# A change to a kernel

A Trainium2 kernel in raw Bass. Each change is traced through the code before it is run; then its result is given, and at the end why.

## The inputs

The reference program's inputs, by name, type and shape:

~~~text
x: float32 [1250, 512]
src: int32 [41250]
dst: int32 [41250]
edge_weight1: float32 [41250, 1]
L0_gnn_eps: float32 [4]
L0_gnn_We: float32 [4, 1, 512]
L0_gnn_be: float32 [4, 512]
L0_gnn_W1: float32 [4, 512, 512]
L0_gnn_b1: float32 [4, 512]
L0_gnn_gamma: float32 [4, 512]
L0_gnn_beta: float32 [4, 512]
L0_gnn_W2: float32 [4, 512, 512]
L0_gnn_b2: float32 [4, 512]
L0_ffn_ln_g: float32 [512]
L0_ffn_ln_b: float32 [512]
L0_ffn_Wq: float32 [512, 512]
L0_ffn_Wk: float32 [512, 512]
L0_ffn_Wv: float32 [512, 512]
L0_ffn_Wo: float32 [512, 512]
L0_ffn_qn_g: float32 [64]
L0_ffn_kn_g: float32 [64]
L0_ffn_gate_W: float32 [512, 8]
L0_ffn_gate_b: float32 [8]
L0_ffn_W1: float32 [8, 512, 256]
L0_ffn_b1: float32 [8, 256]
L0_ffn_W2: float32 [8, 256, 512]
L0_ffn_b2: float32 [8, 512]
L1_gnn_wc: float32 [512, 512]
L1_gnn_wn: float32 [512, 512]
L1_gnn_bias: float32 [512]
L1_ffn_Wa: float32 [3, 160, 160]
L1_ffn_ba: float32 [3, 160]
L1_ffn_Ws: float32 [3, 160, 160]
L1_ffn_bs: float32 [3, 160]
~~~

## The kernel

This version passes the check below. Parts that the changes do not touch are left out, as marked.

~~~python
from contextlib import ExitStack
import concourse.bass as bass
from concourse import mybir
F32 = mybir.dt.float32
BF16 = mybir.dt.bfloat16
I32 = mybir.dt.int32
I16 = mybir.dt.int16
ALU = mybir.AluOpType
ACT = mybir.ActivationFunctionType
AX = mybir.AxisListType
ds = bass.ds
N = 1250
D = 512
E = 41250
P = 128
NP = 125
NB = N // NP
KC = D // P
EP, EC = NP, E // NP
# ... lines 20 to 31 stand in the diff
        self.engine, self.semaphore, self.done = engine, semaphore, 0
    def mark(self, instruction):
        self.done = self.done + 1
        instruction.then_inc(self.semaphore, 1)
    def wait(self):
        self.engine.wait_ge(self.semaphore, self.done)
    def step(self, instruction):
        self.mark(instruction)
        self.wait()
class Kernel:
    def __init__(self, nc, ctx, a, out):
        self.nc, self.ctx, self.a, self.out = nc, ctx, a, out
        self.ident = self.sbuf("identity", [P, P], F32)
        self.x = self.sbuf("x_nodes", [NP, NB, D], F32)
        self.xn = self.sbuf("x_normed", [NP, NB, D], F32)
    def sbuf(self, name, shape, dt, ctx=None):
        return (ctx or self.ctx).enter_context(self.nc.sbuf_tensor(name, shape, dt))
    def psum(self, name, shape, dt, ctx):
        return ctx.enter_context(self.nc.psum_tensor(name, shape, dt))
    def sem(self, name, ctx=None):
        return (ctx or self.ctx).enter_context(self.nc.semaphore(name))
def rows(ap):
    return ap.rearrange("(b p) n -> p b n", p=NP)
def bcast(ap, n, parts=P):
    return ap.rearrange("(a n) -> a n", a=1).broadcast_to([parts, n])
def norm_rows(nc, vec, act, chain, root_ready, root_done, x, y, stats, mv, rstd, turn):
# ... lines 58 to 65 left out
    vec.sem_inc(root_ready, 1)
# ... lines 67 to 72 left out
def edge_tables(k, ctx):
    nc, a = k.nc, k.a
    with ExitStack() as c:
# ... lines 76 to 83 left out
        before = k.sbuf("before", [EP, P], F32, c)
# ... lines 85 to 97 left out
        shift = k.sbuf("shift", [P, NB + 1], F32, c)
# ... lines 99 to 110 left out
        x_loaded = k.sem("x_loaded", c)
        dst_loaded = k.sem("dst_loaded", c)
        consts = k.sem("consts", c)
        pads_set = k.sem("pads_set", c)
        copied = k.sem("copied", c)
        counted = k.sem("counted", c)
        totalled = k.sem("totalled", c)
        planned = k.sem("planned", c)
        next_loaded, in_order = k.sem("next_loaded", c), k.sem("in_order", c)
        checked, ranked = k.sem("order_checked", c), k.sem("ranked", c)
        slot_set, scatter, scattered = k.sem("slot_set", c), k.sem("scatter", c), k.sem("scattered", c)
        tabled = k.sem("tabled", c)
        root_ready = k.sem("root_ready", c)
        root_done = k.sem("root_done", c)
        steps = k.sem("edge_steps", c)
        rank_steps = k.sem("rank_steps", c)
        edges = k.edges
        with nc.Block() as block:
            @block.sync
            def _(sp):
# ... lines 131 to 139 left out
                sp.dma_start(next_i[:], edges[1, EC:EC + E].rearrange("(p c) -> p c", p=EP)[:, 0:1],
                             allow_slow_non_contiguous=True).then_inc(next_loaded, 16)
                sp.wait_ge(planned, 1)
                sp.wait_ge(in_order, 1)
                with sp.Fori(0, NG) as g:
                    off = sp.value_load(off_i[0:1, ds(g, 1)], min_val=0, max_val=E)
                    sp.dma_start(table[:, :, ds(g * TPG, TPG)],
                                 edges[:, ds(off, GE)].rearrange("a (p j) -> p a j", j=TPG)).then_inc(tabled, 16)
            @block.gpsimd
            def _(gp):
                ch = Chain(gp, consts)
                gp.iota(pad[:], [[0, GE]], base=0, channel_multiplier=2 * N).then_inc(pads_set, 1)
                ch.mark(gp.memset(ones[:], 1.0))
                ch.step(gp.memset(k.ident[:], 0.0))
                ch.mark(gp.affine_select(out=k.ident[:], in_=k.ident[:], compare_op=ALU.not_equal, fill=1.0,
                                         base=0, pattern=[[-1, P]], channel_multiplier=1))
                ch.mark(gp.memset(one_row[:], 1.0))
                ch.step(gp.memset(before[:], 0.0))
                ch.mark(gp.affine_select(out=before[:], in_=before[:], compare_op=ALU.is_ge, fill=1.0,
                                         base=0, pattern=[[-1, P]], channel_multiplier=1))
# ... lines 160 to 165 left out
                with gp.If(flag > 0):
                    gp.wait_ge(ranked, 1)
                    gp.wait_ge(copied, 64)
                    with gp.Fori(0, EC) as e:
# ... lines 170 to 174 left out
                        gp.sem_inc(scatter, 1)
# ... lines 176 to 181 left out
                        gp.sem_inc(scatter, 1)
                gp.sem_inc(in_order, 1)
# ... lines 184 to 194 left out
            def _(vec):
# ... lines 196 to 206 left out
                vec.sem_inc(counted, 1)
# ... lines 208 to 210 left out
                vec.sem_inc(checked, 1)
# ... lines 212 to 229 left out
                vec.sem_inc(planned, 1)
                ch.step(vec.tensor_scalar(k.block_d[:], block_f[:], float(D), None, ALU.mult))
                ch.step(vec.tensor_scalar(k.block_n[:], block_f[:], float(NW), None, ALU.mult))
                flag = vec.value_load(disorder[0:1, 0:1], min_val=0, max_val=E)
                with vec.If(flag > 0):
# ... lines 235 to 239 left out
                    for b in range(NB):
                        rs.mark(vec.tensor_scalar(at_least[:], dst_f[:, 0:EC], float(NP * b), None, ALU.is_ge))
                        rs.step(vec.tensor_scalar(mask[:], dst_f[:, 0:EC], float(NP * b + NP), None, ALU.is_lt))
                        rs.step(vec.tensor_tensor(mask[:], mask[:], at_least[:], ALU.mult))
                        rs.step(vec.tensor_tensor_scan(rank[:], one_row[:], mask[:], 0.0, ALU.mult, ALU.add))
                        rs.step(vec.scalar_tensor_tensor(rank[:], rank[:], prior[:, b:b + 1], mask[:], ALU.add,
                                                         ALU.mult))
                        rs.step(vec.tensor_tensor(place[:], place[:], rank[:], ALU.add))
                    for n in range(3):
                        rs.step(vec.tensor_scalar(place_i[:, n, :], place[:], float(n * (E + GE) - 1), None, ALU.add))
                    vec.sem_inc(ranked, 1)
                vec.wait_ge(x_loaded, 16)
                norm_rows(nc, vec, None, ch, root_ready, root_done, k.x, k.xn, stats, mv, rstd, 1)
                vec.wait_ge(tabled, 16 * NG)
                ch.mark(vec.tensor_copy(k.src_i[:], table[:, 0, :]))
                ch.mark(vec.tensor_copy(k.src_f[:], table[:, 0, :]))
                ch.mark(vec.tensor_copy(k.weight[:], table[:, 2, :].bitcast(F32)))
                ch.step(vec.tensor_copy(k.dst_rel[:], table[:, 1, :]))
                for j in range(TPG):
# ... lines 259 to 336 stand in the diff
                                gp.indirect_dma_start(
                                    out=rowsb[:, s, :], out_offset=None, in_=k.node_table[:, :],
                                    in_offset=bass.IndirectOffsetOnAxis(ap=idx[:, h, j:j + 1], axis=0),
                                ).then_inc(gathered[s], 16)
            @block.vector
# ... lines 342 to 386 stand in the diff
                            vec.tensor_copy(uT[:, kc, b0 * NP:(b0 + nb) * NP], tr_ps[0][:, 0:nb * NP]
                                            ).then_inc(turned[0], 1)
                    for ci, (b0, nb) in enumerate(COLS):
# ... lines 390 to 396 stand in the diff
                        vec.bn_aggr(mv[:, m, :], stats[:, m, :, :].rearrange("p c s -> p (c s)")).then_inc(vsteps, 1)
                    vec.wait_ge(vsteps, base + NTR + KC)
                    vec.tensor_scalar(scale[:], mv[:, :, 1], LN_EPS, None, ALU.add).then_inc(vsteps, 1)
                    vec.wait_ge(vsteps, base + NTR + KC + 1)
                    vec.sem_inc(stat_root, 1)
# ... lines 402 to 407 stand in the diff
                    vec.wait_ge(vsteps, base + NTR + KC + 4)
# ... lines 409 to 434 stand in the diff
                            act.activation(hT[:, m, b0 * NP:(b0 + nb) * NP], mm_ps[m][:, 0:nb * NP], ACT.Identity,
                                           bias=cols[:, 0, m:m + 1]).then_inc(evac1, 1)
# ... lines 437 to 466 stand in the diff
                        for i in range(nb):
                            mm = pe.transpose(tr_ps[n % 2][:, i * NP:(i + 1) * NP],
                                              agg[:, b0 + i, kc * P:(kc + 1) * P], k.ident[0:NP, 0:NP])
                        mm.then_inc(transposed, 1)
                    pe.wait_ge(w1_loaded, 16 * (l + 1))
                    for half in turned:
                        pe.wait_ge(half, (l + 1) * (NTR // 2))
                    for ci, (b0, nb) in enumerate(COLS):
                        for m in range(KC):
                            if ci:
                                pe.wait_ge(evac1, l * NTR + (ci - 1) * KC + m + 1)
                            for kc in range(KC):
                                mm = pe.matmul(mm_ps[m][:, 0:nb * NP], w1[:, kc, m * P:(m + 1) * P],
                                               uT[:, kc, b0 * NP:(b0 + nb) * NP], start=(kc == 0),
# ... lines 481 to 488 stand in the diff
                            mm = pe.matmul(mm_ps[b % 4][0:NP, :], hT[:, kc, b * NP:(b + 1) * NP], w2[:, kc, :],
                                           start=(kc == 0), stop=(kc == KC - 1))
                        mm.then_inc(mm2, 1)
HEADS, DH = 8, 64
# ... lines 493 to 499 stand in the diff
        if n >= 2:
            engine.wait_ge(free[n % 2], n // 2)
        for i in range(nb):
            last = engine.transpose(tr_ps[n % 2][:, i * NP:(i + 1) * NP], src[:, b0 + i, kc * P:(kc + 1) * P],
                                    ident[0:NP, 0:NP])
        last.then_inc(ready, 1)
def turned_out(engine, copy, parity, tr_ps, dst, free, ready):
    for n, (c, kc) in enumerate(TURNS):
        if n % 2 == parity:
            b0, nb = COLS[c]
            engine.wait_ge(ready, n + 1)
            copy(dst[:, kc, b0 * NP:(b0 + nb) * NP], tr_ps[parity][:, 0:nb * NP]).then_inc(free[parity], 1)
def weights(ap):
    return ap.rearrange("(c p) n -> p c n", p=P)
def project_qkv(k, a_ctx):
    nc, a = k.nc, k.a
    with ExitStack() as c:
        hx = k.sbuf("hx", [NP, NB, D], F32, c)
        hxT = k.sbuf("hxT", [P, KC, N], F32, c)
        w = k.sbuf("qkv_w", [P, 3, KC, D], F32, c)
        ln_g = k.sbuf("ln_g", [P, D], F32, c)
        ln_b = k.sbuf("ln_b", [P, D], F32, c)
# ... lines 522 to 525 left out
        square = k.sbuf("square", [NP, 2, D], F32, c)
        normed = k.sbuf("head_normed", [NP, 2, D], F32, c)
        sq_sum = k.sbuf("sq_sum", [NP, 2, HEADS], F32, c)
        tr_ps = [k.psum(f"qtr_ps{i}", [P, BANK], F32, c) for i in range(2)]
        mm_ps = [k.psum(f"qmm_ps{i}", [P, BANK], F32, c) for i in range(3)]
        S = lambda name: k.sem(name, c)
# ... lines 532 to 537 left out
        ITEMS = [(i, b) for i in range(2) for b in range(NB)]
        with nc.Block() as block:
            @block.sync
            def _(sp):
                sp.dma_start(ln_g[:], bcast(a["L0_ffn_ln_g"], D)).then_inc(ln_loaded, 16)
                sp.dma_start(ln_b[:], bcast(a["L0_ffn_ln_b"], D)).then_inc(ln_loaded, 16)
# ... lines 544 to 550 left out
            def _(vec):
# ... lines 552 to 561 left out
                for n in range(len(ITEMS) + 1):
                    if n < len(ITEMS):
# ... lines 564 to 570 left out
                        vec.sem_inc(summed, 1)
                    if n >= 1:
# ... lines 573 to 577 left out
                        vec.tensor_tensor(normed[:, m % 2, :].rearrange("p (h d) -> p h d", d=DH),
                                          mm_ps[m % 3][0:NP, :].rearrange("p (h d) -> p h d", d=DH),
                                          sq_sum[:, m % 2, :].unsqueeze(2).broadcast_to([NP, HEADS, DH]),
                                          ALU.mult).then_inc(scaled, 1)
                vec.wait_ge(scaled, len(ITEMS))
            @block.scalar
            def _(act):
# ... lines 585 to 588 left out
                for n in range(len(ITEMS) + 2):
                    if n < len(ITEMS):
# ... lines 591 to 593 left out
                        act.activation(square[:, n % 2, :], mm_ps[n % 3][0:NP, :], ACT.Square).then_inc(squared, 1)
                        act.wait_ge(summed, n + 1)
                        act.activation(sq_sum[:, n % 2, :], sq_sum[:, n % 2, :], ACT.Sqrt).then_inc(rooted, 1)
                    if n >= 2:
                        i, b = ITEMS[n - 2]
                        act.wait_ge(qk_turned, n - 1)
                        act.activation((k.qT, k.kT)[i][:, :, b * NP:(b + 1) * NP],
                                       tr_ps[n % 2][:, 0:KC * NP].rearrange("p (c n) -> p c n", c=KC), ACT.Copy,
                                       scale=gains[:, i:i + 1]).then_inc(stored, 1)
                for b in range(NB):
                    act.wait_ge(v_ready, b + 1)
                    act.activation(k.v[:, b, :], mm_ps[(len(ITEMS) + b) % 3][0:NP, :], ACT.Copy).then_inc(v_stored, 1)
            @block.tensor
            def _(pe):
                pe.wait_ge(hx_ready, NB)
                turn_rows(pe, tr_ps, hx, k.ident, free, ready)
                for half in free:
                    pe.wait_ge(half, len(TURNS) // 2)
# ... lines 612 to 637 left out
def attend(k, a_ctx):
# ... lines 639 to 641 left out
    NCELL = len(CELLS)
# ... lines 643 to 645 left out
    with ExitStack() as c:
# ... lines 647 to 657 left out
        S = lambda name: k.sem(name, c)
# ... lines 659 to 663 left out
        VS = 3
# ... lines 665 to 667 left out
        with nc.Block() as block:
            @block.gpsimd
            def _(gp):
# ... lines 671 to 674 left out
                with gp.Fori(0, PAIRS) as pr:
                    gp.wait_ge(pair_free, pr + 1)
                    gp.tensor_copy(qp[:], k.qT[:].rearrange("p c n -> p (c n)")[:, ds(pr * N, N)]).then_inc(staged[0], 1)
                    gp.tensor_copy(kp[:], k.kT[:].rearrange("p c n -> p (c n)")[:, ds(pr * N, N)]).then_inc(staged[1], 1)
                    gp.tensor_copy(vp[:], k.v[:, :, ds(pr * P, P)]).then_inc(staged[2], 1)
            @block.tensor
            def _(pe):
                pe.sem_inc(pair_free, 1)
                pe.sem_inc(out_done, 1)
                with pe.Fori(0, PAIRS) as pr:
# ... lines 685 to 697 left out
                    for n, (hh, i) in enumerate(CELLS):
# ... lines 699 to 701 left out
                        for j, (t0, nt) in enumerate(TS[n]):
                            m = TCOUNT[n] + j
                            half = m % 2
                            if m >= 2:
                                pe.wait_ge(evac[half], pr * PER[half] + evac_count(m - 1, half))
# ... lines 707 to 719 left out
                    pe.sem_inc(pair_free, 1)
# ... lines 721 to 730 left out
            def _(vec):
                with vec.Fori(0, PAIRS) as pr:
                    def soft(n):
                        hh, i = CELLS[n]
                        base = (pr * NCELL + n) * VS
# ... lines 736 to 738 left out
                        vec.wait_ge(steps, base + 1)
                        vec.tensor_reduce(peak[:, n % 2:n % 2 + 1], s_ps[n % 2][0:NP, 0:(i + 1) * NP], AX.X,
                                          ALU.max, negate=True).then_inc(steps, 1)
                        vec.wait_ge(steps, base + 2)
                        vec.tensor_scalar(peak[:, n % 2:n % 2 + 1], peak[:, n % 2:n % 2 + 1], float(DH) ** 0.5,
                                          None, ALU.mult).then_inc(peaked, 1)
                        vec.wait_ge(peaked, pr * NCELL + n + 1)
                        vec.sem_inc(steps, 1)
                    vec.wait_ge(mask_set, 2)
                    soft(0)
                    for n, (hh, i) in enumerate(CELLS):
# ... lines 750 to 757 left out
                        vec.tensor_scalar(o, o_ps[0:NP, (n % 2) * DH:(n % 2 + 1) * DH], mass[:, n % 2:n % 2 + 1], None,
                                          ALU.mult).then_inc(out_done, 1)
            @block.scalar
            def _(act):
                with act.Fori(0, PAIRS) as pr:
                    def expo(n):
# ... lines 764 to 768 left out
                        act.activation(prob[:, n % 2, 0:(i + 1) * NP], s_ps[n % 2][0:NP, 0:(i + 1) * NP], ACT.Exp,
                                       bias=peak[:, n % 2:n % 2 + 1], scale=float(DH) ** 0.5,
# ... lines 771 to 776 left out
def mixture(k, a_ctx):
    nc, a = k.nc, k.a
    NCH = len(COLS)
    HID = NCH * FC
    with ExitStack() as c:
# ... lines 782 to 786 left out
        b2 = k.sbuf("moe_b2", [EXPERTS, D], F32, c)
# ... lines 788 to 795 left out
        tr_ps = [k.psum(f"mtr_ps{i}", [P, BANK], F32, c) for i in range(2)]
        mm_ps = [k.psum(f"mmm_ps{i}", [P, BANK], F32, c) for i in range(2)]
        out_ps = [k.psum(f"out_ps{i}", [P, BANK], F32, c) for i in range(3)]
        gate_ps = k.psum("gate_ps", [P, BANK], F32, c)
        S = lambda name: k.sem(name, c)
# ... lines 801 to 807 left out
        with nc.Block() as block:
            @block.sync
            def _(sp):
                sp.dma_start(wo[:], weights(a["L0_ffn_Wo"])).then_inc(wo_loaded, 16)
                sp.dma_start(gw[:], weights(a["L0_ffn_gate_W"])).then_inc(gate_loaded, 16)
                sp.dma_start(gb[:], bcast(a["L0_ffn_gate_b"], EXPERTS)).then_inc(gate_loaded, 16)
                sp.dma_start(b2[:], a["L0_ffn_b2"]).then_inc(gate_loaded, 16)
                sp.dma_start(b1[:], a["L0_ffn_b1"].rearrange("e (c p) -> p e c", p=P),
                             allow_slow_non_contiguous=True).then_inc(gate_loaded, 16)
                with sp.Fori(0, EXPERTS // 2) as q:
                    for h in range(2):
                        sp.wait_ge(expert_free, 2 * q + h + 1)
                        sp.dma_start(w1[:, h], a["L0_ffn_W1"].rearrange("e (c p) n -> p (e c) n", p=P)
                                     [:, ds((2 * q + h) * KC, KC), :]).then_inc(expert_loaded[h], 16)
                        sp.dma_start(w2[:, h], a["L0_ffn_W2"].rearrange("e (c p) n -> p (e c) n", p=P)
                                     [:, ds((2 * q + h) * FC, FC), :]).then_inc(expert_loaded[h], 16)
            @block.tensor
            def _(pe):
# ... lines 826 to 830 left out
                for n, (ci, m) in enumerate(TURNS):
                    b0, nb = COLS[ci]
# ... lines 833 to 845 left out
                def hidden(q, h):
                    pe.wait_ge(expert_loaded[h], 32 * (q + 1))
                    for j in range(HID):
                        ci, m = divmod(j, FC)
                        b0, nb = COLS[ci]
# ... lines 851 to 887 left out
            def _(act):
                turned_out(act, lambda o, i: act.activation(o, i, ACT.Copy), 1, tr_ps, oT, free, ready)
                for n, (ci, m) in enumerate(TURNS):
                    b0, nb = COLS[ci]
# ... lines 892 to 900 left out
                with act.Fori(0, EXPERTS // 2) as q:
                    for h in range(2):
# ... lines 903 to 906 left out
                        for j in range(HID):
                            ci, m = divmod(j, FC)
                            b0, nb = COLS[ci]
# ... lines 910 to 941 left out
def neighbour_mean(k, a_ctx):
# ... lines 943 to 945 left out
    with ExitStack() as c:
        pairs = k.sbuf("pair_counts", [NP, NB, NW], F32, c)
        beta = k.sbuf("beta", [NP, NB, D], F32, c)
        with ExitStack() as c1:
# ... lines 950 to 952 left out
            bias = k.sbuf("gnn_bias", [P, D], F32, c1)
# ... lines 954 to 956 left out
            tr_ps = [k.psum(f"ntr_ps{i}", [P, BANK], F32, c1) for i in range(2)]
            mm_ps = [k.psum(f"nmm_ps{i}", [P, BANK], F32, c1) for i in range(4)]
            S = lambda name: k.sem(name, c1)
# ... lines 960 to 962 left out
            with nc.Block() as block:
# ... lines 964 to 982 left out
                def _(act):
# ... lines 984 to 986 left out
                    for b in range(NB):
                        act.wait_ge(beta_ready, b + 1)
                        act.activation(beta[:, b, :], mm_ps[b % 2][0:NP, :], ACT.Copy).then_inc(beta_set, 1)
                @block.tensor
                def _(pe):
                    pe.wait_ge(steps, 3 * NB + 2)
                    turn_rows(pe, tr_ps, k.xn, k.ident, free, ready)
                    for half in free:
                        pe.wait_ge(half, len(TURNS) // 2)
# ... lines 996 to 1004 left out
        with ExitStack() as c2:
# ... lines 1006 to 1009 left out
            S = lambda name: k.sem(name, c2)
            iota_set, cleared = S("iota_set"), S("pairs_cleared")
            hots, slot_free, counted, bank_free = S("pair_hots"), S("pair_slot_free"), S("pair_counted"), S("pair_bank_free")
            with nc.Block() as block:
# ... lines 1014 to 1018 left out
                def _(pe):
                    pe.sem_inc(slot_free, SL)
                    with pe.Fori(0, NG // 2) as q:
                        for h in range(2):
                            pe.wait_ge(bank_free, 2 * q + h + 1)
                            for j in range(TPG):
# ... lines 1025 to 1030 left out
                                last.then_inc(slot_free, 1)
                            pe.wait_ge(slot_free, SL + q * SL + (h + 1) * TPG)
                            pe.sem_inc(counted, 1)
                @block.vector
                def _(vec):
                    vec.memset(pairs[:], 0.0).then_inc(cleared, 1)
                    vec.wait_ge(cleared, 1)
                    vec.sem_inc(bank_free, 2)
                    vec.wait_ge(iota_set, 1)
                    def tiles(q, h):
                        for j in range(TPG):
                            s = h * TPG + j
                            t = q * SL + s
                            vec.wait_ge(slot_free, q * SL + s + 1)
                            vec.tensor_scalar(hot_d[:, s, :], k.iota_dst[:], k.dst_rel[:, ds(t, 1)], None,
                                              ALU.is_equal).then_inc(hots, 1)
                            vec.tensor_scalar(hot_s[:, s, :], iota_s[:], k.src_f[:, ds(t, 1)], None,
                                              ALU.is_equal).then_inc(hots, 1)
                    def add(g, bank):
                        at = vec.value_load(k.block_n[0:1, ds(g, 1)], min_val=0, max_val=(NB - 1) * NW)
                        vec.wait_ge(counted, g + 1)
                        vec.wait_ge(bank_free, g + 2)
                        into = pairs[:].rearrange("p b n -> p (b n)")[:, ds(at, NW)].rearrange("p (c n) -> p c n", c=3)
                        vec.tensor_tensor(into, pair_ps[bank][0:NP, :].rearrange("p (c n) -> p c n", c=3)[:, :, 0:NWC],
                                          into, ALU.add).then_inc(bank_free, 1)
# ... lines 1056 to 1064 left out
                    vec.wait_ge(bank_free, NG + 2)
        with ExitStack() as c3:
            ones = k.sbuf("ones_col", [P, 2], F32, c3)
            inv = k.sbuf("inv_count", [NP, NB], F32, c3)
            sum_ps = [k.psum(f"mean_ps{i}", [P, BANK], F32, c3) for i in range(2)]
            cnt_ps = [k.psum(f"cnt_ps{i}", [P, BANK], F32, c3) for i in range(2)]
            S = lambda name: k.sem(name, c3)
            ones_set, summed, meaned, steps = S("ones_set"), S("mean_summed"), S("mean_in"), S("steps6")
            with nc.Block() as block:
# ... lines 1074 to 1089 left out
                def _(vec):
                    ch = Chain(vec, steps)
                    for b in range(NB):
                        vec.wait_ge(summed, b + 1)
                        ch.step(vec.reciprocal(inv[:, b:b + 1], cnt_ps[b % 2][0:NP, 0:1]))
                        vec.scalar_tensor_tensor(k.x[:, b, :], sum_ps[b % 2][0:NP, :], inv[:, b:b + 1], k.x[:, b, :],
                                                 ALU.mult, ALU.add).then_inc(meaned, 1)
                    vec.wait_ge(meaned, NB)
MARK_AX, OP_ADD, OP_SUB = 0, 1, 2
ALU_LO, NIBBLE = 16, 16
# ... lines 1100 to 1105 left out
def nibble_unit(k, a_ctx):
    nc, a = k.nc, k.a
    FEATS = 4
    NCH = len(COLS)
    ITEMS = [(pipe, pos, ci) for pipe in range(2) for pos in range(2) for ci in range(NCH)]
    with ExitStack() as c:
# ... lines 1112 to 1125 left out
        b2 = k.sbuf("pipe_b2", [P, 2, 2], F32, c)
# ... lines 1127 to 1133 left out
        tr_ps = [k.psum(f"gtr_ps{i}", [P, BANK], F32, c) for i in range(2)]
# ... lines 1135 to 1137 left out
        S = lambda name: k.sem(name, c)
# ... lines 1139 to 1144 left out
        with nc.Block() as block:
            @block.sync
            def _(sp):
                for i, p in enumerate(("a", "s")):
# ... lines 1149 to 1155 left out
                    for layer in range(2):
                        sp.dma_start(b01[:, i, layer, :], bb[layer].rearrange("(c p) -> p c", p=GH),
                                     allow_slow_non_contiguous=True).then_inc(loaded, 16)
                    sp.dma_start(b2[:, i, :], bcast(bb[2, RESULT:CARRY_OUT + 1], 2)).then_inc(loaded, 16)
# ... lines 1160 to 1169 left out
            def _(pe):
# ... lines 1171 to 1183 left out
                def layer1(n):
                    pipe, pos, ci = ITEMS[n]
                    b0, nb = COLS[ci]
                    for m in range(2):
                        if n >= 1:
                            pe.wait_ge(h1_set, 2 * (n - 1) + m + 1)
                        pe.matmul(l1_ps[m][0:GH, 0:nb * NP], w0[:, pipe, m * GH:(m + 1) * GH],
                                  featT[:, pos, b0 * NP:(b0 + nb) * NP], start=True, stop=True).then_inc(l1_ready, 1)
                layer1(0)
                for n, (pipe, pos, ci) in enumerate(ITEMS):
                    b0, nb = COLS[ci]
# ... lines 1195 to 1211 left out
            def _(act):
# ... lines 1213 to 1215 left out
                for n in range(2 * NCH):
                    pos, ci = divmod(n, NCH)
                    b0, nb = COLS[ci]
# ... lines 1219 to 1221 left out
                for n, (pipe, pos, ci) in enumerate(ITEMS):
                    nb = COLS[ci][1]
                    for m in range(2):
# ... lines 1225 to 1227 left out
                        act.activation(h1[:, n % 2, m, 0:nb * NP], l1_ps[m][0:GH, 0:nb * NP], ACT.Relu,
                                       bias=b01[:, pipe, 0, m:m + 1]).then_inc(h1_set, 1)
            @block.vector
            def _(vec):
# ... lines 1232 to 1247 left out
                vec.sem_inc(feat_set, 1)
# ... lines 1249 to 1269 left out
                for pipe, on_p in enumerate((add_on, sub_on)):
                    for pos in range(2):
                        ch.mark(vec.tensor_tensor(y[:, :, pipe, pos, :], y[:, :, pipe, pos, :],
                                                  on_p.unsqueeze(2).broadcast_to([NP, NB, 2]), ALU.mult))
# ... lines 1274 to 1279 left out
                hot = win[:, :, 0:2 * NIBBLE]
                for pos in range(2):
                    ch.mark(vec.tensor_tensor(hot[:, :, pos * NIBBLE:(pos + 1) * NIBBLE],
                                              rise[0:NP, :].unsqueeze(1).broadcast_to([NP, NB, NIBBLE]),
                                              pick[:, :, pos, 0].unsqueeze(2).broadcast_to([NP, NB, NIBBLE]),
                                              ALU.is_equal))
                ch.mark(vec.tensor_scalar(some[:, :, 0], pick[:, :, 1, 1], 0.5, None, ALU.is_gt))
                ch.wait()
                ch.mark(vec.tensor_tensor(hot, hot, on.unsqueeze(2).broadcast_to([NP, NB, 2 * NIBBLE]), ALU.mult))
                ch.step(vec.tensor_tensor(some[:, :, 0], some[:, :, 0], on, ALU.mult))
                out_cols = k.xn[:, :, OUTPUT_LO:OUTPUT_LO + 2 * NIBBLE]
                ch.mark(vec.scalar_tensor_tensor(out_cols, hot, 2.0, out_cols, ALU.mult, ALU.add))
                ch.step(vec.tensor_tensor(k.xn[:, :, CARRY], k.xn[:, :, CARRY], some[:, :, 0], ALU.add))
                ch.step(vec.tensor_tensor(k.x[:], k.x[:], k.xn[:], ALU.add))
                vec.sem_inc(final, 1)
def program(nc, a, out):
    with ExitStack() as ctx:
        k = Kernel(nc, ctx, a, out)
        k.edges = nc.dram_tensor("edge_list", (3, E + GE), I32, kind="Internal").ap()
        k.node_table = nc.dram_tensor("node_table", (N, D), F32, kind="Internal").ap()
        k.block_d = k.sbuf("block_d", [P, NG], I32)
        k.block_n = k.sbuf("block_n", [P, NG], I32)
# ... lines 1302 to 1307 stand in the diff
        gine_layers(k, ctx)
        k.xo = k.xn
        with ExitStack() as c:
            k.qT = k.sbuf("qT", [P, PAIRS, N], F32, c)
            k.kT = k.sbuf("kT", [P, PAIRS, N], F32, c)
            k.v = k.sbuf("v_nodes", [NP, NB, D], F32, c)
            project_qkv(k, c)
            attend(k, c)
        mixture(k, ctx)
        neighbour_mean(k, ctx)
        nibble_unit(k, ctx)
def kernel(**inputs):
    import numpy as np
    import concourse.bacc as bacc
    from concourse.bass_utils import run_bass_kernel_spmd as run
    nc = bacc.Bacc("TRN2", target_bir_lowering=False, num_devices=1)
    arrays, args = {}, {}
    for name, value in inputs.items():
        v = np.ascontiguousarray(value)
        if name == "edge_weight1":
            v = v.reshape(-1)
# ... lines 1329 to 1335 stand in the diff
    r = run(nc, [arrays], core_ids=[0])
    return r.results[0]["out_x"]
~~~

## The check

Each version is built for the chip and then run in the instruction-level simulator with its race detector on. The run must end, and the outputs must be finite and agree with the reference within bounds. A version can fail by a data race, a semaphore race, a deadlock, NaN or inf, wrong values, a read of memory that it has not written, or a refusal by the build. The simulator fills memory that was never written with NaN and refuses most reads of bytes that still belong to an earlier tile.

## Change 1, to the kernel above

~~~diff
--- before.py
+++ after.py
@@ -20,12 +20,13 @@
 TPG = 4
 GE = TPG * P
 NG = -(-(E + NB * (GE - 1)) // GE)
-NG += NG % 2
+NG += -NG % 6
 T = NG * TPG
 L = 4
 LN_EPS = 1e-5
 BANK = 512
 COLS = [(0, 4), (4, 4), (8, 2)]
+TURNS = [(c, kc) for c in range(len(COLS)) for kc in range(KC)]
 NW = 1251
 class Chain:
     def __init__(self, engine, semaphore):
@@ -259,78 +260,87 @@
                     v = k.dst_rel[:].rearrange("p (g j) -> p g j", j=TPG)[:, :, j]
                     ch.mark(vec.scalar_tensor_tensor(v, block_f[:], -float(NP), v, ALU.mult, ALU.add))
                 ch.wait()
+                ch.step(vec.tensor_scalar(k.dst_neg[:], k.dst_rel[:], -1.0, None, ALU.mult))
 def gine_layers(k, ctx):
     nc, a = k.nc, k.a
-    SLOTS = 2 * TPG
+    GPL = 3
+    SLOTS = GPL * TPG
+    ROUNDS = NG // GPL
+    assert NG % GPL == 0
     with ExitStack() as c:
         agg = k.sbuf("agg", [NP, NB, D], F32, c)
         uT = k.sbuf("uT", [P, KC, N], F32, c)
         hT = k.sbuf("hT", [P, KC, N], F32, c)
-        xe = k.sbuf("xe", [NP, NB, D], F32, c)
+        xe = k.sbuf("xe", [NP, 2, D], F32, c)
         w1 = k.sbuf("gine_w1", [P, KC, D], F32, c)
         w2 = k.sbuf("gine_w2", [P, KC, D], F32, c)
         we = k.sbuf("we_rows", [P, D], F32, c)
         be = k.sbuf("be_rows", [P, D], F32, c)
         b2 = k.sbuf("b2_rows", [P, D], F32, c)
-        eps = k.sbuf("eps1", [P, L], F32, c)
+        eps = k.sbuf("eps1", [P, L + 1], F32, c)
         cols = k.sbuf("gine_cols", [P, 3, KC], F32, c)
         rowsb = k.sbuf("gathered_rows", [P, SLOTS, D], F32, c)
         hot = k.sbuf("one_hot_dst", [P, SLOTS, P], F32, c)
-        idx = k.sbuf("idx_slot", [P, 2, TPG], I32, c)
+        away = k.sbuf("dst_distance", [P, SLOTS, P], F32, c)
+        idx = k.sbuf("idx_slot", [P, GPL, TPG], I32, c)
         stats = k.sbuf("bn_stats", [P, KC, len(COLS), 6], F32, c)
         mv = k.sbuf("bn_mv", [P, KC, 2], F32, c)
         scale = k.sbuf("bn_scale", [P, KC], F32, c)
         shift = k.sbuf("bn_shift", [P, KC], F32, c)
-        sum_ps = [k.psum(f"sum_ps{i}", [P, BANK], F32, c) for i in range(2)]
-        tr_ps = [k.psum(f"tr_ps{i}", [P, BANK], F32, c) for i in range(2)]
+        sum_ps = [k.psum(f"sum_ps{i}", [P, BANK], F32, c) for i in range(GPL)]
         mm_ps = [k.psum(f"mm_ps{i}", [P, BANK], F32, c) for i in range(4)]
+        tr_ps = mm_ps[0:2]
         S = lambda name: k.sem(name, c)
-        table_sent = S("table_sent")
-        eps_loaded = S("eps_loaded")
-        par_loaded, w1_loaded, w2_loaded = S("par_loaded"), S("w1_loaded"), S("w2_loaded")
+        eps_loaded, be_loaded = S("eps_loaded"), S("be_loaded")
+        table_sent = [S(f"table_sent{i}") for i in range(2)]
+        we_loaded, par_loaded, w1_loaded, w2_loaded = S("we_loaded"), S("par_loaded"), S("w1_loaded"), S("w2_loaded")
         idx_set, slot_free = S("idx_set"), S("slot_free")
         gathered = [S(f"gathered{i}") for i in range(SLOTS)]
-        mixed, hot_ready, relued = S("mixed"), S("hot_ready"), S("relued")
+        mixed, relued = S("mixed"), S("relued")
+        hot_vec, hot_act, away_set = S("hot_by_vector"), S("hot_by_scalar"), S("away_set")
         group_summed, bank_free = S("group_summed"), S("bank_free")
-        layer_may = S("layer_may")
-        started, agg_done = S("layer_started"), S("agg_done")
+        rows_in, agg_done, be_free = S("rows_in"), S("agg_done"), S("be_free")
         xe_set = S("xe_set")
         transposed, turned = S("transposed"), [S("turned_vec"), S("turned_act")]
         mm1, evac1 = S("mm1"), S("evac1")
         stat_root, root_done, coef, bn_done = S("stat_root"), S("root_done"), S("coef"), S("bn_done")
         mm2, added2, x_new = S("mm2"), S("added2"), S("x_new")
         vsteps, stats_in, gathering = S("gine_vsteps"), S("stats_in"), S("gathering")
+        layer_over = S("layer_over")
         NTR = len(COLS) * KC
         with nc.Block() as block:
             @block.sync
             def _(sp):
-                sp.dma_start(eps[:], bcast(a["L0_gnn_eps"], L)).then_inc(eps_loaded, 16)
+                sp.dma_start(eps[:, 0:L], bcast(a["L0_gnn_eps"], L)).then_inc(eps_loaded, 16)
+                sp.dma_start(be[:], a["L0_gnn_be"][0:1, :].broadcast_to([P, D])).then_inc(be_loaded, 16)
                 with sp.Fori(0, L) as l:
-                    sp.wait_ge(layer_may, l + 1)
-                    sp.dma_start(we[:], a["L0_gnn_We"][ds(l, 1), 0, :].broadcast_to([P, D])).then_inc(par_loaded, 16)
-                    sp.dma_start(be[:], a["L0_gnn_be"][ds(l, 1), :].broadcast_to([P, D])).then_inc(par_loaded, 16)
+                    sp.wait_ge(layer_over, l + 1)
+                    sp.dma_start(we[:], a["L0_gnn_We"][ds(l, 1), 0, :].broadcast_to([P, D])
+                                 ).then_inc(we_loaded, 16)
+                    for b in range(NB):
+                        sp.wait_ge(xe_set, l * NB + b + 1)
+                        sp.dma_start(k.node_table[NP * b:NP * b + NP, :], xe[:, b % 2, :]
+                                     ).then_inc(table_sent[b % 2], 16)
+                    sp.wait_ge(be_free, l + 1)
+                    sp.dma_start(be[:], a["be_next"][ds(l, 1), :].broadcast_to([P, D])).then_inc(be_loaded, 16)
                     sp.dma_start(b2[:], a["L0_gnn_b2"][ds(l, 1), :].broadcast_to([P, D])).then_inc(par_loaded, 16)
                     for n, name in enumerate(("L0_gnn_b1", "L0_gnn_gamma", "L0_gnn_beta")):
                         sp.dma_start(cols[:, n, :], a[name].rearrange("l (c p) -> p l c", p=P)[:, ds(l, 1), :],
-                                     allow_slow_non_contiguous=True
-                                     ).then_inc(par_loaded, 16)
+                                     allow_slow_non_contiguous=True).then_inc(par_loaded, 16)
                     sp.dma_start(w1[:], a["L0_gnn_W1"].rearrange("l (c p) n -> p (l c) n", p=P)[:, ds(l * KC, KC), :]
                                  ).then_inc(w1_loaded, 16)
                     sp.dma_start(w2[:], a["L0_gnn_W2"].rearrange("l (c p) n -> p (l c) n", p=P)[:, ds(l * KC, KC), :]
                                  ).then_inc(w2_loaded, 16)
-                    for b in range(NB):
-                        sp.wait_ge(xe_set, l * NB + b + 1)
-                        sp.dma_start(k.node_table[NP * b:NP * b + NP, :], xe[:, b, :]).then_inc(table_sent, 16)
             @block.gpsimd
             def _(gp):
                 with gp.Fori(0, L) as l:
-                    with gp.Fori(0, NG // 2) as q:
-                        for h in range(2):
-                            tile = l * T + q * SLOTS + h * TPG
-                            gp.wait_ge(slot_free, tile + TPG)
+                    with gp.Fori(0, ROUNDS) as q:
+                        for h in range(GPL):
+                            gp.wait_ge(slot_free, l * T + q * SLOTS + h * TPG + TPG)
                             gp.tensor_copy(idx[:, h, :], k.src_i[:, ds(q * SLOTS + h * TPG, TPG)]).then_inc(idx_set, 1)
-                            gp.wait_ge(table_sent, (l + 1) * NB * 16)
-                            gp.wait_ge(idx_set, (l * (NG // 2) + q) * 2 + h + 1)
+                            for sent in table_sent:
+                                gp.wait_ge(sent, (l + 1) * (NB // 2) * 16)
+                            gp.wait_ge(idx_set, (l * ROUNDS + q) * GPL + h + 1)
                             gp.sem_inc(gathering, 1)
                             for j in range(TPG):
                                 s = h * TPG + j
@@ -342,45 +352,53 @@
             def _(vec):
                 vs = Chain(vec, vsteps)
                 vec.wait_ge(eps_loaded, 16)
-                vs.step(vec.tensor_scalar(eps[:], eps[:], 1.0, None, ALU.add))
-                vec.sem_inc(layer_may, 1)
+                vs.step(vec.tensor_scalar(eps[:, 0:L], eps[:, 0:L], 1.0, None, ALU.add))
+                vs.step(vec.memset(eps[:, L:L + 1], 1.0))
+                vec.sem_inc(layer_over, 1)
                 vec.sem_inc(slot_free, SLOTS)
-                vec.sem_inc(bank_free, 2)
+                vec.sem_inc(bank_free, GPL)
+                def to_table(l, b, again):
+                    if again or b >= 2:
+                        vec.wait_ge(table_sent[b % 2], 16 * (l * (NB // 2) + b // 2))
+                    vec.tensor_tensor(xe[:, b % 2, :], k.xn[:, b, :], be[0:NP, :], ALU.add).then_inc(xe_set, 1)
+                    vec.tensor_scalar(agg[:, b, :], k.xn[:, b, :], eps[0:NP, ds(l, 1)], None,
+                                      ALU.mult).then_inc(rows_in, 1)
                 def tiles(l, q, h):
                     for j in range(TPG):
                         s = h * TPG + j
                         t = q * SLOTS + s
-                        vec.wait_ge(gathered[s], 16 * (l * (NG // 2) + q + 1))
+                        vec.wait_ge(gathered[s], 16 * (l * ROUNDS + q + 1))
                         vec.scalar_tensor_tensor(rowsb[:, s, :], we[:], k.weight[:, ds(t, 1)], rowsb[:, s, :],
                                                  ALU.mult, ALU.add).then_inc(mixed, 1)
-                        vec.tensor_scalar(hot[:, s, :], k.iota_dst[:], k.dst_rel[:, ds(t, 1)], None,
-                                          ALU.is_equal).then_inc(hot_ready, 1)
+                        if j % 2 == 0:
+                            vec.tensor_scalar(hot[:, s, :], k.iota_dst[:], k.dst_rel[:, ds(t, 1)], None,
+                                              ALU.is_equal).then_inc(hot_vec, 1)
                 def add(l, g, bank):
                     at = vec.value_load(k.block_d[0:1, ds(g, 1)], min_val=0, max_val=(NB - 1) * D)
                     vec.wait_ge(group_summed, l * NG + g + 1)
-                    vec.wait_ge(bank_free, l * NG + g + 2)
+                    vec.wait_ge(bank_free, l * NG + g + GPL)
                     into = agg[:].rearrange("p b n -> p (b n)")[:, ds(at, D)]
                     vec.tensor_tensor(into, sum_ps[bank][0:NP, :], into, ALU.add).then_inc(bank_free, 1)
+                vec.wait_ge(be_loaded, 16)
+                for b in range(NB):
+                    to_table(0, b, False)
+                vec.wait_ge(xe_set, NB)
+                vec.sem_inc(be_free, 1)
                 with vec.Fori(0, L) as l:
-                    vec.wait_ge(par_loaded, 96 * (l + 1))
-                    vec.wait_ge(layer_may, l + 1)
-                    for b in range(NB):
-                        vec.tensor_tensor(xe[:, b, :], k.xn[:, b, :], be[0:NP, :], ALU.add).then_inc(xe_set, 1)
-                        vec.tensor_scalar(agg[:, b, :], k.xn[:, b, :], eps[0:NP, ds(l, 1)], None,
-                                          ALU.mult).then_inc(started, 1)
-                    vec.wait_ge(started, NB * (l + 1))
-                    tiles(l, 0, 0)
-                    tiles(l, 0, 1)
-                    add(l, 0, 0)
-                    with vec.Fori(1, NG // 2) as q:
-                        tiles(l, q, 0)
-                        add(l, 2 * q - 1, 1)
-                        tiles(l, q, 1)
-                        add(l, 2 * q, 0)
-                    add(l, NG - 1, 1)
-                    vec.wait_ge(bank_free, (l + 1) * NG + 2)
+                    vec.wait_ge(we_loaded, 16 * (l + 1))
+                    vec.wait_ge(rows_in, NB * (l + 1))
+                    for h in range(GPL):
+                        tiles(l, 0, h)
+                        if h:
+                            add(l, h - 1, h - 1)
+                    with vec.Fori(1, ROUNDS) as q:
+                        for h in range(GPL):
+                            tiles(l, q, h)
+                            add(l, GPL * q + h - 1, (h - 1) % GPL)
+                    add(l, NG - 1, GPL - 1)
+                    vec.wait_ge(bank_free, (l + 1) * NG + GPL)
                     vec.sem_inc(agg_done, 1)
-                    for n, (ci, kc) in enumerate((ci, kc) for ci in range(len(COLS)) for kc in range(KC)):
+                    for n, (ci, kc) in enumerate(TURNS):
                         if n % 2 == 0:
                             b0, nb = COLS[ci]
                             vec.wait_ge(transposed, l * NTR + n + 1)
@@ -390,7 +408,7 @@
                         for m in range(KC):
                             vec.wait_ge(evac1, l * NTR + ci * KC + m + 1)
                             vec.bn_stats(stats[:, m, ci, :], hT[:, m, b0 * NP:(b0 + nb) * NP]).then_inc(vsteps, 1)
-                    base = 1 + l * (NTR + KC + 5)
+                    base = 2 + l * (NTR + KC + 5)
                     vec.wait_ge(vsteps, base + NTR)
                     vec.sem_inc(stats_in, 1)
                     for m in range(KC):
@@ -402,6 +420,7 @@
                     vec.wait_ge(root_done, l + 1)
                     vec.reciprocal(scale[:], scale[:]).then_inc(vsteps, 1)
                     vec.wait_ge(vsteps, base + NTR + KC + 2)
+                    vec.wait_ge(par_loaded, 64 * (l + 1))
                     vec.tensor_tensor(scale[:], scale[:], cols[:, 1, :], ALU.mult).then_inc(vsteps, 1)
                     vec.wait_ge(vsteps, base + NTR + KC + 3)
                     vec.tensor_tensor(shift[:], mv[:, :, 0], scale[:], ALU.mult).then_inc(vsteps, 1)
@@ -409,26 +428,42 @@
                     vec.tensor_tensor(shift[:], cols[:, 2, :], shift[:], ALU.subtract).then_inc(vsteps, 1)
                     vec.wait_ge(vsteps, base + NTR + KC + 5)
                     vec.sem_inc(coef, 1)
-                    for b in range(NB):
-                        vec.wait_ge(mm2, l * NB + b + 1)
-                        vec.tensor_tensor(k.xn[:, b, :], mm_ps[b % 4][0:NP, :], b2[0:NP, :], ALU.add
-                                          ).then_inc(added2, 1)
-                vec.wait_ge(x_new, L * NB)
+                    for b in range(NB + 2):
+                        if b < NB:
+                            vec.wait_ge(mm2, l * NB + b + 1)
+                            vec.tensor_tensor(k.xn[:, b, :], mm_ps[b % 4][0:NP, :], b2[0:NP, :], ALU.add
+                                              ).then_inc(added2, 1)
+                        if b == 2:
+                            vec.wait_ge(be_loaded, 16 * (l + 2))
+                        if b >= 2:
+                            vec.wait_ge(x_new, l * NB + b - 1)
+                            to_table(l + 1, b - 2, True)
+                    vec.wait_ge(xe_set, (l + 2) * NB)
+                    vec.sem_inc(be_free, 1)
                 vec.tensor_tensor(k.x[:], k.x[:], k.xn[:], ALU.add).then_inc(vsteps, 1)
-                vec.wait_ge(vsteps, 2 + L * (NTR + KC + 5))
+                vec.wait_ge(vsteps, 3 + L * (NTR + KC + 5))
             @block.scalar
             def _(act):
                 with act.Fori(0, L) as l:
-                    with act.Fori(0, NG // 2) as q:
-                        for s in range(SLOTS):
-                            act.wait_ge(mixed, l * T + q * SLOTS + s + 1)
+                    with act.Fori(0, ROUNDS) as q:
+                        for s in range(0, SLOTS, 2):
+                            tile = l * T + q * SLOTS + s
+                            act.wait_ge(mixed, tile + 1)
                             act.activation(rowsb[:, s, :], rowsb[:, s, :], ACT.Relu).then_inc(relued, 1)
-                    for n, (ci, kc) in enumerate((ci, kc) for ci in range(len(COLS)) for kc in range(KC)):
+                            act.activation(away[:, s, :], k.iota_dst[:], ACT.Abs,
+                                           bias=k.dst_neg[:, ds(q * SLOTS + s + 1, 1)]).then_inc(away_set, 1)
+                            act.wait_ge(mixed, tile + 2)
+                            act.activation(rowsb[:, s + 1, :], rowsb[:, s + 1, :], ACT.Relu).then_inc(relued, 1)
+                            act.wait_ge(away_set, (l * ROUNDS + q) * (SLOTS // 2) + s // 2 + 1)
+                            act.activation(hot[:, s + 1, :], away[:, s, :], ACT.Relu, bias=1.0, scale=-1.0
+                                           ).then_inc(hot_act, 1)
+                    for n, (ci, kc) in enumerate(TURNS):
                         if n % 2 == 1:
                             b0, nb = COLS[ci]
                             act.wait_ge(transposed, l * NTR + n + 1)
                             act.activation(uT[:, kc, b0 * NP:(b0 + nb) * NP], tr_ps[1][:, 0:nb * NP], ACT.Copy
                                            ).then_inc(turned[1], 1)
+                    act.wait_ge(par_loaded, 64 * (l + 1))
                     for ci, (b0, nb) in enumerate(COLS):
                         for m in range(KC):
                             act.wait_ge(mm1, l * NTR + ci * KC + m + 1)
@@ -437,30 +472,34 @@
                     act.wait_ge(stat_root, l + 1)
                     act.activation(scale[:], scale[:], ACT.Sqrt).then_inc(root_done, 1)
                     act.wait_ge(coef, l + 1)
-                    for m in range(KC):
-                        act.activation(hT[:, m, :], hT[:, m, :], ACT.Relu, bias=shift[:, m:m + 1],
-                                       scale=scale[:, m:m + 1]).then_inc(bn_done, 1)
+                    for b0, nb in COLS:
+                        for m in range(KC):
+                            part = hT[:, m, b0 * NP:(b0 + nb) * NP]
+                            act.activation(part, part, ACT.Relu, bias=shift[:, m:m + 1],
+                                           scale=scale[:, m:m + 1]).then_inc(bn_done, 1)
                     for b in range(NB):
                         act.wait_ge(added2, l * NB + b + 1)
                         act.activation(k.xn[:, b, :], k.xn[:, b, :], ACT.Relu).then_inc(x_new, 1)
                     act.wait_ge(x_new, (l + 1) * NB)
-                    act.sem_inc(layer_may, 1)
+                    act.sem_inc(layer_over, 1)
             @block.tensor
             def _(pe):
                 with pe.Fori(0, L) as l:
-                    with pe.Fori(0, NG // 2) as q:
-                        for h in range(2):
-                            pe.wait_ge(bank_free, l * NG + 2 * q + h + 1)
+                    with pe.Fori(0, ROUNDS) as q:
+                        for h in range(GPL):
+                            pe.wait_ge(bank_free, l * NG + GPL * q + h + 1)
                             for j in range(TPG):
                                 s = h * TPG + j
-                                pe.wait_ge(hot_ready, l * T + q * SLOTS + s + 1)
-                                pe.wait_ge(relued, l * T + q * SLOTS + s + 1)
+                                tile = l * T + q * SLOTS + s
+                                half = (l * ROUNDS + q) * (SLOTS // 2) + s // 2 + 1
+                                pe.wait_ge(hot_act if j % 2 else hot_vec, half)
+                                pe.wait_ge(relued, tile + 1)
                                 pe.matmul(sum_ps[h][:], hot[:, s, :], rowsb[:, s, :], start=(j == 0),
                                           stop=(j == TPG - 1)).then_inc(slot_free, 1)
                             pe.wait_ge(slot_free, SLOTS + l * T + q * SLOTS + h * TPG + TPG)
                             pe.sem_inc(group_summed, 1)
                     pe.wait_ge(agg_done, l + 1)
-                    for n, (ci, kc) in enumerate((ci, kc) for ci in range(len(COLS)) for kc in range(KC)):
+                    for n, (ci, kc) in enumerate(TURNS):
                         b0, nb = COLS[ci]
                         if n >= 2:
                             pe.wait_ge(turned[n % 2], l * (NTR // 2) + n // 2)
@@ -481,8 +520,9 @@
                                                stop=(kc == KC - 1))
                             mm.then_inc(mm1, 1)
                     pe.wait_ge(w2_loaded, 16 * (l + 1))
-                    pe.wait_ge(bn_done, (l + 1) * KC)
                     for b in range(NB):
+                        if b % 4 == 0:
+                            pe.wait_ge(bn_done, l * NTR + (b // 4 + 1) * KC)
                         if b >= 4:
                             pe.wait_ge(added2, l * NB + b - 3)
                         for kc in range(KC):
@@ -493,7 +533,6 @@
 PAIRS = HEADS // 2
 EXPERTS, FF = 8, 256
 FC = FF // P
-TURNS = [(c, kc) for c in range(len(COLS)) for kc in range(KC)]
 def turn_rows(engine, tr_ps, src, ident, free, ready):
     for n, (c, kc) in enumerate(TURNS):
         b0, nb = COLS[c]
@@ -1302,6 +1341,7 @@
         k.src_i = k.sbuf("src_i", [P, T], I32)
         k.src_f = k.sbuf("src_f", [P, T], F32)
         k.dst_rel = k.sbuf("dst_rel", [P, T], F32)
+        k.dst_neg = k.sbuf("dst_neg", [P, T], F32)
         k.weight = k.sbuf("weight", [P, T], F32)
         k.iota_dst = k.sbuf("iota_dst", [P, P], F32)
         edge_tables(k, ctx)
@@ -1329,7 +1369,10 @@
         if name in ("L1_ffn_Wa", "L1_ffn_Ws"):
             v = np.ascontiguousarray(v.transpose(0, 2, 1))
         arrays[f"in_{name}"] = v
-        args[name] = nc.dram_tensor(f"in_{name}", v.shape, mybir.dt.from_np(v.dtype), kind="ExternalInput").ap()
+        if name == "L0_gnn_be":
+            arrays["in_be_next"] = np.concatenate([v[1:], v[-1:]])
+    for name, v in arrays.items():
+        args[name[3:]] = nc.dram_tensor(name, v.shape, mybir.dt.from_np(v.dtype), kind="ExternalInput").ap()
     args["edge_weight1"] = args["edge_weight1"].bitcast(I32)
     out = nc.dram_tensor("out_x", (N, D), F32, kind="ExternalOutput").ap()
     program(nc, args, out)
~~~

### Trace

1. The diff, in order.
- Constants: `NG += -NG % 6`; `TURNS` moves to the top.
- `edge_tables`: one new `k.dst_neg` write.
- `gine_layers` allocations: `GPL = 3`, `SLOTS = 12`; `xe` shrinks to 2 slots; `eps` gains a column; `away` is new; three `sum_ps`; `tr_ps = mm_ps[0:2]`. Semaphores `table_sent[2]`, `we_loaded`, `be_loaded`, `be_free`, `rows_in`, `hot_vec`, `hot_act`, `away_set` and `layer_over` appear.
- sync: loads are reordered; `be` is prefetched from `be_next`; the table is sent from two `xe` slots.
- gpsimd: rounds of three groups.
- vector: `to_table`, half of the one-hots, and the next layer's table rows written inside the current layer's tail.
- scalar: the odd one-hots by Abs and Relu; normalisation by column part.
- tensor: new counts for three banks and split one-hot waits.
- `program` and `kernel`: `dst_neg` allocation and the `be_next` input.

2. Constants. E + 10·511 = 46360, and divided by 512 this rounds up to 91. -91 % 6 = 5, so NG = 96 and T = 384. 96 divides by 3, giving ROUNDS = 32, and by 2, so `neighbour_mean`'s `NG // 2` still works. How the planner fills the groups past the real ones stands in left-out lines.

3. `k.dst_neg`. It follows `ch.wait()`, which covers the marked writes to `k.dst_rel`, and `ch.step` waits for its own completion. It is written over all [P, T] before its first read as a ScalarE bias. In and out are fp32 SBUF; legal.

4. Space. In the GINE scope `xe` gives back 16384 bytes; `rowsb` takes 8192 more, `hot` 2048, `away` 6144, `idx` 16. The near balance is plain; the global tables add about 1.8 KiB. PSUM falls from eight tensors to 3 + 4 = 7.

5. Does `tr_ps = mm_ps[0:2]` collide? Transposes begin after `agg_done` for layer l, and vector reaches that only after issuing the previous layer's `mm_ps` reads and waiting for `xe_set` and other counts; those reads are confirmed through `added2`, `x_new` and the following rows. The first projection matmul into banks 0 and 1 follows `for half in turned: pe.wait_ge(half, (l + 1) * (NTR // 2))`, that is 6 copies each. Closed.

6. One-hot on ScalarE. With integers, relu(1 - |iota - dst|) is 1 on equality and 0 otherwise. For s = 0, q = 0 the Abs writes `away[:, 0, :]` with the bias of tile 1, and the Relu waits `away_set` for 0 + 0 + 1. For s = 10 in round 31 of layer 0 the count is 31·6 + 5 + 1 = 192, matching 32·6 increments. The Trainium skill lists immediate scale and bias for ACTIVATE. PE's wait for tile 1 is `hot_act` at 1, for tile 2 `hot_vec` at 2. Both agree with production order.

7. Can a slot of `hot` or `rowsb` be overwritten while PE reads it? gpsimd waits `slot_free` at l·T + q·12 + h·4 + 4; with 12 credits, q = 1, h = 0 needs 16, so four matmuls are complete. The gather, `mixed` and ScalarE's later write all follow that wait. `idx` reuse is covered because those matmuls needed the gathered rows. Closed.

8. Three banks. `bank_free` starts at 3. PE waits l·96 + 3q + h + 1: group 3 needs 4, so one add is complete. `add` waits for g + 3, the increments of all earlier adds plus the credits. At the end 96 + 3 = 99. The counts hold.

9. Input parameters. `be_next` is put into `arrays` under `in_be_next`, and `name[3:]` yields `be_next`. `par_loaded` gets four loads, 64 per layer, matching its waits. `eps[0:NP, ds(l, 1)]` reaches column 4 in the last tail, which was set to 1.0 by memset. `vsteps` starts at 2, agreeing with `base = 2 + ...`.

10. First table fill. Vector raises `layer_over` to 1 before `to_table(0, b, False)`. Row b = 2 waits `table_sent[0]` at 16·1, which sync supplies in trip l = 0 after sending block 0. Block 8 waits for 64, four sends. `xe_set` reaches 10, `be_free` becomes 1, sync reloads `be`, `be_loaded` becomes 32, and sync issues the layer's remaining loads. The fill completes: each of `table_sent` is 80.

11. Sync then enters trip l = 1. Its first line is `sp.wait_ge(layer_over, l + 1)`, so it needs 2. `layer_over` has only two writers: vector's single start increment, and ScalarE's `act.sem_inc(layer_over, 1)` after `act.wait_ge(x_new, (l + 1) * NB)`. For layer 0 that is ten `x_new` increments.

12. Can layer 0's tail on vector produce those ten? The loop is `for b in range(NB + 2)`:
- b = 0 and 1: `added2` becomes 1 and 2.
- b = 2: `added2` 3, `be_loaded` at 32 is satisfied, `x_new` at 1 is satisfied, and `to_table(1, 0, True)` waits `table_sent[0]` at 16·5 = 80. Satisfied by layer 0's sends.
- b = 3: `to_table(1, 1, True)` waits `table_sent[1]` at 80. Satisfied.
- b = 4: `added2` 5, `x_new` at 3 is satisfied, then `to_table(1, 2, True)` waits `table_sent[0]` at 16·(5 + 1) = 96.

13. Who supplies 96? Only sync's send of block 0 in trip l = 1, because trip 0 gave exactly five increments of 16 on that semaphore. That send stands behind `layer_over` at 2. `layer_over` needs `x_new` at 10, the tenth Relu waits `added2` at 10, and `added2` stands at 5 with vector stopped before block 5. The cycle is vector → sync → scalar → vector. Could sync pass early from another increment? No other line raises `layer_over`, and vector's own next increment to any of these lies beyond the wait. It is independent of timing.

14. Remaining places: `bn_done` per column part is l·12 + 4, 8, 12 at b = 0, 4, 8, and each part covers the hT columns read up to the next such b. The two `xe` slots themselves are properly protected by their `table_sent` waits, the same waits that close the cycle.

15. Weighing. The rewritten counts of layer 0's gather, one-hot and bank loops agree, and no earlier unordered access was found. The certain fault is in layer 0's tail: vector waits at block 2 of the next table for a send that sync issues only after the whole layer is over, while the layer cannot end without vector. The forecast is a hang on every schedule.

Verdict before the run: it deadlocks (chance of passing: 3 in 100).

### Result

The version deadlocked.

~~~text
DeadlockException: Deadlock detected!
simulate(): machine quiescent with 24 timeline(s) still parked — deadlock:
  Core 0: SP waits for ACT, ACT waits for DVE, DVE waits for SP.
  The program has branches, so an instruction said to be still to come may never run.
  Core 0: SP is stuck at I-6582 (FusedRegOps, just before kernel.py:318): layer_over (Sem168) is 1 and must be >= 2. ACT I-1586 (EventSemaphore, just after kernel.py:482) would add 1, but comes 10 instructions after I-1566, where ACT is stuck.
  Core 0: ACT is stuck at I-1566 (Activation, kernel.py:482): added2 (Sem163) is 5 and must be >= 6. DVE I-1205 (TensorTensor, kernel.py:434) adds 1 on each pass
~~~

## Trying a fix

Steps 12 and 13 found it: SP wants `layer_over` 2, ACT `added2` 6; the cut message omits DVE's `table_sent[0]` 96. Sends must precede that wait. The last tail repeats the slip, wanting 336 where four trips give 320, so a fifth table needs sending and awaiting.

~~~diff
--- before.py
+++ after.py
@@ -315,11 +315,11 @@
                 sp.dma_start(be[:], a["L0_gnn_be"][0:1, :].broadcast_to([P, D])).then_inc(be_loaded, 16)
                 with sp.Fori(0, L) as l:
-                    sp.wait_ge(layer_over, l + 1)
-                    sp.dma_start(we[:], a["L0_gnn_We"][ds(l, 1), 0, :].broadcast_to([P, D])
-                                 ).then_inc(we_loaded, 16)
                     for b in range(NB):
                         sp.wait_ge(xe_set, l * NB + b + 1)
                         sp.dma_start(k.node_table[NP * b:NP * b + NP, :], xe[:, b % 2, :]
                                      ).then_inc(table_sent[b % 2], 16)
+                    sp.wait_ge(layer_over, l + 1)
+                    sp.dma_start(we[:], a["L0_gnn_We"][ds(l, 1), 0, :].broadcast_to([P, D])
+                                 ).then_inc(we_loaded, 16)
                     sp.wait_ge(be_free, l + 1)
                     sp.dma_start(be[:], a["be_next"][ds(l, 1), :].broadcast_to([P, D])).then_inc(be_loaded, 16)
@@ -332,4 +332,10 @@
                     sp.dma_start(w2[:], a["L0_gnn_W2"].rearrange("l (c p) n -> p (l c) n", p=P)[:, ds(l * KC, KC), :]
                                  ).then_inc(w2_loaded, 16)
+                for b in range(NB):
+                    sp.wait_ge(xe_set, L * NB + b + 1)
+                    sp.dma_start(k.node_table[NP * b:NP * b + NP, :], xe[:, b % 2, :]
+                                 ).then_inc(table_sent[b % 2], 16)
+                for sent in table_sent:
+                    sp.wait_ge(sent, (L + 1) * (NB // 2) * 16)
             @block.gpsimd
             def _(gp):
@@ -443,4 +449,5 @@
                 vec.tensor_tensor(k.x[:], k.x[:], k.xn[:], ALU.add).then_inc(vsteps, 1)
                 vec.wait_ge(vsteps, 3 + L * (NTR + KC + 5))
+                vec.wait_ge(rows_in, (L + 1) * NB)
             @block.scalar
             def _(act):
~~~

The sends of a table now wait only for `xe_set`, while the parameter loads still follow `layer_over`. The fifth table brings each `table_sent` to 400 and `rows_in` to 50, both awaited before the buffers are given up. It overwrites `node_table` only after the last gathers have landed. No space is added. The remaining risk is a fault in the later layers, which the hang kept from running. Chance of passing: 85 in 100.

The patched version stopped with an error in the simulator.

~~~text
RuntimeError: Attempt to wait on semaphore #116 x_final but uncleared and last updated by root_ready
~~~

### A second try, on top of the first

The deadlock is gone and a fault that it hid shows. `x_final` has number 116, which `root_ready` of `edge_tables` used. The printed creations run upward: sixteen stand before `root_ready`, so `x_loaded` is 100, and `layer_over` comes out at 168, as the first message had it. `edge_tables` ends at 119; the numbers it gave back are likely taken again only when the 256 run out. The change set that off: `gine_layers` went from 39 semaphores to 49, mostly by twelve `gathered`. The repair has to give back those ten. One `gathered` per group saves nine: gpsimd issues its four gathers only after the slots' matmuls, so a wait for all 64 is exact. Letting `eps` and the first `be` share `be_loaded`, awaited at 32, saves the tenth.

~~~diff
--- before.py
+++ after.py
@@ -292,9 +292,9 @@
         tr_ps = mm_ps[0:2]
         S = lambda name: k.sem(name, c)
-        eps_loaded, be_loaded = S("eps_loaded"), S("be_loaded")
+        be_loaded = S("be_loaded")
         table_sent = [S(f"table_sent{i}") for i in range(2)]
         we_loaded, par_loaded, w1_loaded, w2_loaded = S("we_loaded"), S("par_loaded"), S("w1_loaded"), S("w2_loaded")
         idx_set, slot_free = S("idx_set"), S("slot_free")
-        gathered = [S(f"gathered{i}") for i in range(SLOTS)]
+        gathered = [S(f"gathered{i}") for i in range(GPL)]
         mixed, relued = S("mixed"), S("relued")
         hot_vec, hot_act, away_set = S("hot_by_vector"), S("hot_by_scalar"), S("away_set")
@@ -312,5 +312,5 @@
             @block.sync
             def _(sp):
-                sp.dma_start(eps[:, 0:L], bcast(a["L0_gnn_eps"], L)).then_inc(eps_loaded, 16)
+                sp.dma_start(eps[:, 0:L], bcast(a["L0_gnn_eps"], L)).then_inc(be_loaded, 16)
                 sp.dma_start(be[:], a["L0_gnn_be"][0:1, :].broadcast_to([P, D])).then_inc(be_loaded, 16)
                 with sp.Fori(0, L) as l:
@@ -354,9 +354,9 @@
                                     out=rowsb[:, s, :], out_offset=None, in_=k.node_table[:, :],
                                     in_offset=bass.IndirectOffsetOnAxis(ap=idx[:, h, j:j + 1], axis=0),
-                                ).then_inc(gathered[s], 16)
+                                ).then_inc(gathered[h], 16)
             @block.vector
             def _(vec):
                 vs = Chain(vec, vsteps)
-                vec.wait_ge(eps_loaded, 16)
+                vec.wait_ge(be_loaded, 32)
                 vs.step(vec.tensor_scalar(eps[:, 0:L], eps[:, 0:L], 1.0, None, ALU.add))
                 vs.step(vec.memset(eps[:, L:L + 1], 1.0))
@@ -374,5 +374,5 @@
                         s = h * TPG + j
                         t = q * SLOTS + s
-                        vec.wait_ge(gathered[s], 16 * (l * ROUNDS + q + 1))
+                        vec.wait_ge(gathered[h], 16 * TPG * (l * ROUNDS + q + 1))
                         vec.scalar_tensor_tensor(rowsb[:, s, :], we[:], k.weight[:, ds(t, 1)], rowsb[:, s, :],
                                                  ALU.mult, ALU.add).then_inc(mixed, 1)
@@ -386,5 +386,5 @@
                     into = agg[:].rearrange("p b n -> p (b n)")[:, ds(at, D)]
                     vec.tensor_tensor(into, sum_ps[bank][0:NP, :], into, ALU.add).then_inc(bank_free, 1)
-                vec.wait_ge(be_loaded, 16)
+                vec.wait_ge(be_loaded, 32)
                 for b in range(NB):
                     to_table(0, b, False)
@@ -441,5 +441,5 @@
                                               ).then_inc(added2, 1)
                         if b == 2:
-                            vec.wait_ge(be_loaded, 16 * (l + 2))
+                            vec.wait_ge(be_loaded, 16 * (l + 3))
                         if b >= 2:
                             vec.wait_ge(x_new, l * NB + b - 1)
~~~

With 39 semaphores in `gine_layers` again, every later number falls by ten, back to where the passing kernel had it, so `x_final` should be 106 places of the range away from any reuse that kernel lacked. `be_loaded` ends at 96, matching 16·(3 + 3), and each `gathered` at 8192. The risks are a limit on that count and an unseen rule behind the numbering; the phases after the layers otherwise keep their counts. Chance of passing: 84 in 100.

The patched version passed the check.

The run confirms both mends together, in the simulator only; the patched version was not run on a chip. The hang is cured. A group's first tile now waits for all four gathers, and a fifth table that nothing gathers is sent. Of the ten added semaphores "mostly by twelve `gathered`" explains four. The reuse order and `x_final`'s place are guesses at left-out lines; "106 places" rests on nothing printed. Nothing printed shows either that the repair had to give back all ten, only that giving them back was enough. The `rows_in` wait is unproven alone.

## Why change 1 failed

Two rules decide the case. A slot's reuse may not wait for a transfer that stands behind its issuer's wait for the end of the stage that reuses it. Before the change `xe` had a slot per block, and vector had no wait of its own on `table_sent`; the sends of a layer's table did not stand behind that layer's end.

The second rule is a budget: the Trainium skill's overview gives 256 semaphores per NeuronCore, so a kernel that creates more than are free over its phases has to take numbers again. By the messages' numbers `edge_tables` starts at 100, so fewer than 256 were left for the phases. The simulator refuses a wait on one that was not cleared since its earlier owner raised it. The message shows that `x_final` took the number of `root_ready`. Giving back the ten that `gine_layers` had gained was enough to pass, which fits a count that ran past the range; that the range ran out is inferred, since how numbers are handed on is not printed.

A chip would hang too on the first fault (not run): the hang guide among the skill pages names an unsatisfiable set of semaphore waits as a usual cause.

The trace in hindsight. The forecast was right. Steps 10 to 13 decided it, and their counts hold in the recount.

Step 13 stops at the first cycle; the last layer's tail asks for a table that no trip sends. Step 1 lists the newly named semaphores but leaves out that `gathered` grows from eight to twelve, and step 4 weighs SBUF and PSUM. Nothing counts the semaphores, and their total led to the second fault.

Step 2 rested on left-out lines for how the planner fills the extra groups. The stop in layer 0's tail shows that layer 0's edge rounds ended; the pass of the patched version covers the later layers, in the simulator only.

To carry over. When a row buffer shrinks to two slots and its producer moves into the previous layer's tail, check that the consumer freeing the slots is not itself held until that tail ends; count the frees available against the first reuse and the last, and count added semaphores over the whole kernel as well as bytes.
